# A change to a kernel

A Trainium2 kernel in raw Bass. Each change is traced through the code before it is run; then its result is given, and at the end why.

## The inputs

From the reference program:

~~~python
kernel_name = 'mk_gnn_resnorm_d4_gnn_r16_e42ae9'
~~~

The reference program's inputs, by name, type and shape:

~~~text
x: float32 [6250, 128]
src: int32 [100000]
dst: int32 [100000]
edge_attr_4: float32 [100000, 4]
edge_attr_8: float32 [100000, 8]
node_vec1: float32 [6250, 1]
L0_gnn_w_lin1_s: float32 [32, 32]
L0_gnn_w_lin1_v: float32 [32, 32]
L0_gnn_fc_w1: float32 [8, 64]
L0_gnn_fc_w2: float32 [64, 128]
L0_gnn_w_lin2_s: float32 [64, 32]
L0_gnn_w_lin2_v: float32 [64, 32]
L1_gnn_W0: float32 [128, 256]
L1_gnn_b0: float32 [256]
L1_gnn_W1: float32 [256, 256]
L1_gnn_b1: float32 [256]
L1_gnn_W2: float32 [256, 256]
L1_gnn_b2: float32 [256]
L1_gnn_W3: float32 [256, 128]
L1_gnn_b3: float32 [128]
L1_gnn_a0: float32 [1]
L1_gnn_a1: float32 [1]
L1_gnn_a2: float32 [1]
L1_gnn_g0: float32 [256]
L1_gnn_beta0: float32 [256]
L1_gnn_g1: float32 [256]
L1_gnn_beta1: float32 [256]
L1_gnn_g2: float32 [256]
L1_gnn_beta2: float32 [256]
L2_gnn_W_self: float32 [128, 128]
L2_gnn_b_self: float32 [128]
L2_gnn_W_neigh: float32 [128, 128]
L2_gnn_b_neigh: float32 [128]
L3_gnn_W_src: float32 [128, 128]
L3_gnn_W_dst: float32 [128, 128]
L3_gnn_att_src: float32 [2, 64]
L3_gnn_att_dst: float32 [2, 64]
L3_gnn_bias: float32 [128]
L3_gnn_prelu_w: float32 [128]
~~~

## The kernel

This version passes the check below. Parts that the changes do not touch are left out, as marked.

~~~python
import numpy as np
import concourse.bass as bass
from concourse import mybir
from contextlib import ExitStack
F32 = mybir.dt.float32
I32 = mybir.dt.int32
F16 = mybir.dt.float16
U32 = mybir.dt.uint32
ALU = mybir.AluOpType
ACT = mybir.ActivationFunctionType
AX = mybir.AxisListType
P = 128
N = 6250
E = 100000
D = 128
HID = 256
MUL = 32
NT = -(-N // P)
NB = NT + 1
# ... lines 20 to 22 left out
PADKEY = NT * P
G8 = 8
NG = 104
# ... lines 26 to 28 left out
SCG = TC // G8
REST = TC - SCG * G8
PW = 136
EV, SRC, LO = 128, 131, 132
AW = 260
GW = 260
EPS = 1e-5
SILU_NORM = 1.6791767923989418
NEG = -1.0e38
SEGT = 5
NSEG = NB // SEGT
HEADS, CH = 2, 64
# ... lines 41 to 43 left out
        self.sem, self.n = sem, 0
class Steps:
    def __init__(self, eng, count):
        self.eng, self.c, self.turn, self.per, self.k = eng, count, None, 0, 0
    def loop(self, turn, per):
        self.turn, self.per, self.k = turn, per, 0
# ... lines 50 to 52 left out
        self.turn = None
# ... lines 54 to 62 left out
    def wait(self, but=0):
        self.eng.wait_ge(self.c.sem, self.reached() - but)
class Chip:
    def __init__(self, nc, ctx):
        self.nc, self.ctx = nc, ctx
        sb = self.sb
        self.ps = ctx.enter_context(nc.psum_tensor("ps", [P, 8, 512], F32))
        self.ident = sb("ident", [P, P])
# ... lines 71 to 74 left out
        self.eps = sb("eps", [P, 1])
        self.x = sb("x", [P, NB, D])
        self.acc = sb("acc", [P, NB, AW])
        self.mv = sb("mv", [P, NB, 2])
        self.rstd = sb("rstd", [P, NB])
        self.dinv = sb("dinv", [P, NB])
        self.idx = {k: sb(f"index_{k}", [P, NCH], I32) for k in ("dst", "src")}
        self.lo = {k: sb(f"place_{k}", [P, NCH]) for k in ("dst", "src")}
        self.bin_of = {k: sb(f"bin_of_{k}", [1, NCH], I32) for k in ("dst", "src")}
        self.rows = sb("rows", [P, 2, G8, GW])
        self.hot = sb("hot", [P, 2, G8, P])
        self.pay = sb("pay", [P, 2, G8, PW])
        self.iota_c = self.hot[0:64, 0, :, :].rearrange("p j n -> p (j n)")[:, 0:NCH]
        sem = self.sem
# ... lines 89 to 94 left out
        self.store = sem("store_done")
# ... lines 96 to 101 left out
    def sb(self, name, shape, dt=F32):
        return self.ctx.enter_context(self.nc.sbuf_tensor(name, shape, dt))
    def sem(self, name):
        return Count(self.ctx.enter_context(self.nc.semaphore(name)))
# ... lines 106 to 108 left out
def tiles(ap, n, width):
    return ap.rearrange("(n p) f -> p n f", p=P)
# ... lines 111 to 147 left out
        def _(sp):
            sp.wait_ge(c.dve.sem, 2)
            for k in ("dst", "src"):
                sp.dma_start(s.key[k][:, 0:TC - 1], A[k + "_main"]).then_inc(s.keys_loaded.sem, 16)
                sp.dma_start(s.key[k][0:TAIL, TC - 1:TC], A[k + "_tail"]).then_inc(s.keys_loaded.sem, 16)
            sp.wait_ge(s.keys_loaded.sem, 64)
# ... lines 154 to 158 left out
    st = Steps(dve, c.dve)
# ... lines 160 to 189 left out
    for i, bank in enumerate((banks[3], banks[0])):
# ... lines 191 to 210 left out
    to, each = (s.pos_i, NCH) if k == "dst" else (pos, 1024)
    st(dve.scalar_tensor_tensor(to[:, :], s.run[:, :], float(each), s.mask[:, :], ALU.mult, ALU.add)).wait()
def sort_pe(c, s, pe, banks):
# ... lines 214 to 220 left out
    for i, bank in enumerate((banks[3], banks[0])):
        last = pe.matmul(c.ps[0:1, bank, 0:half], c.ones[0:NT, 0:1], s.past[0:NT, i * half:(i + 1) * half],
# ... lines 223 to 228 left out
    st = Steps(dve, c.dve)
# ... lines 230 to 232 left out
def sort_dst(c, A, s):
    nc = c.nc
    with nc.Block() as block:
        @block.vector
        def _(dve):
            sort_dve(c, s, dve, "dst", (4, 5, 6, 7))
            fields(c, s, dve, "src", "dst", s.fld[:, :, 4], s.fld[:, :, 5])
        @block.tensor
        def _(pe):
            sort_pe(c, s, pe, (4, 5, 6, 7))
        @block.sync
        def _(sp):
            sp.dma_start(s.attr[:, 0:TC - 1, :], A["ea4_main"]).then_inc(s.attr_loaded.sem, 16)
            sp.dma_start(s.attr[0:TAIL, TC - 1, :], A["ea4_tail"]).then_inc(s.attr_loaded.sem, 16)
            for dst, src in s.weights:
                sp.dma_start(dst, src).then_inc(c.load.sem, 16)
            sp.dma_start(c.x[:, 0:NT - 1, :], tiles(A["x"][0:(NT - 1) * P, :], NT - 1, D)).then_inc(c.load.sem, 16)
            sp.dma_start(c.x[0:LASTN, NT - 1, :], A["x"][(NT - 1) * P:N, :]).then_inc(c.load.sem, 16)
        @block.scalar
        def _(act):
            width = 2 * G8 * PW
            view = s.dst_rows.rearrange("(p j) w -> p (j w)", p=P)
            src = c.pay[:, :, :, :].rearrange("p h g w -> p (h g w)")
            with act.Fori(0, NG // 2) as i:
                act.dma_start(view[:, bass.ds(i * width, width)], src).then_inc(s.prefilled.sem, 16)
# ... lines 258 to 261 left out
def groups(eng, total, body, ahead=0, per=2):
# ... lines 263 to 271 left out
def after(i, h, by=1, per=2):
# ... lines 273 to 281 left out
def scatter_dst(c, A, s):
# ... lines 283 to 289 left out
    with nc.Block() as block:
        @block.sync
        def _(sp):
            def load(i, h, n):
                q = 2 * i + h
                width = G8 * P if n == G8 else E - SCG * G8 * P
                if not first(i):
                    sp.wait_ge(m.h_mm.sem, q * 2 - 2 + m.h_mm.n)
                sp.dma_start(s.ea8[:, h, 0:width], A["ea8"][:, at(q, G8 * P, 0, width)]).then_inc(m.ea[h].sem, 16)
            all_groups(sp, load)
        @block.tensor
        def _(pe):
            def mlp(i, h, n):
# ... lines 303 to 310 left out
                for b in range(2):
# ... lines 312 to 314 left out
                    for j in range(min(4, n - 4 * b)):
                        last = pe.matmul(c.ps[:, 2 + b, j * P:(j + 1) * P], s.hid[:, b, j * P:(j + 1) * P],
                                         s.fc2[:, :], start=True, stop=True)
                    last.then_inc(m.w_mm.sem, 1)
# ... lines 319 to 323 left out
            mlp(n0, 0, G8)
            mlp(n0, 1, REST)
        @block.vector
        def _(dve):
# ... lines 328 to 333 stand in the diff
        def _(act):
            def payload(i, h, n):
                q = 2 * i + h
                for b in range(2):
# ... lines 338 to 345 left out
                for b in range(2):
# ... lines 347 to 351 left out
                    for j in range(k):
                        last = nc.scalar.activation(to[:, j, :, 0, :], w4[:, j, :, 0, :], ACT.Copy,
                                                    scale=s.attr[:, at(q, G8, 4 * b + j, 1), 0])
                    last.then_inc(m.copied.sem, 1)
# ... lines 356 to 359 left out
        def _(pool):
            pool.wait_ge(s.prefilled.sem, s.prefilled.n)
            for q in range(SCG + 1):
                c.hold(pool, m.copied, m.copied.n + 2 * q + 2)
                for j in range(G8 if q < SCG else REST):
                    t = q * G8 + j
                    pool.indirect_dma_start(s.dst_rows, bass.IndirectOffsetOnAxis(ap=s.pos_i[:, t:t + 1], axis=0),
                                            c.pay[:, q % 2, j, :], None).then_inc(m.sc[q % 2].sem, 16)
            pool.wait_ge(m.sc[0].sem, m.sc[0].n + 16 * G8 * (n0 + 1))
            pool.wait_ge(m.sc[1].sem, m.sc[1].n + 16 * (G8 * n0 + REST))
# ... lines 370 to 380 left out
        def _(dve):
            st = Steps(dve, c.dve)
            st(dve.tensor_copy(s.kept_place, s.pos["src"]))
            st(dve.tensor_copy(s.kept_value, s.vsrc))
def split_src(c, s, dve):
    st = Steps(dve, c.dve)
# ... lines 387 to 396 left out
        def _(pool):
            pool.iota(s.wide, pattern=[[1, NCH]], base=0, channel_multiplier=0,
                      allow_small_or_imprecise_dtypes=True)
            pool.iota(s.narrow, pattern=[[1, P]], base=0, channel_multiplier=0,
                      allow_small_or_imprecise_dtypes=True)
def join_src(c, s, dve):
    v, st = c.nc.vector, Steps(dve, c.dve)
    st(v.tensor_copy(s.sum_i, s.sums[:, 1, :])).wait()
    st(v.tensor_scalar(s.sum_h, s.sum_i, 8, None, ALU.arith_shift_right))
    st(v.tensor_scalar(s.sum_i, s.sum_i, 255, None, ALU.bitwise_and)).wait()
    st(v.tensor_copy(s.sums[:, 1, :], s.sum_h))
    st(v.tensor_scalar(c.lo["src"][:, :], s.sum_i, -1.0, None, ALU.add)).wait()
    st(v.scalar_tensor_tensor(c.idx["src"][:, :], s.sums[:, 0, :], 4.0, s.sums[:, 1, :], ALU.mult, ALU.add))
def load_bins(c, eng, k, q):
    _, vals = c.nc.values_load_multi_w_load_instructions(
        c.bin_of[k][0:1, at(q, G8, 0, G8)], engines=[eng], min_val=0, max_val=NB - 1,
        skip_runtime_bounds_check_because="the sort makes them from 0 to NB - 1")
# ... lines 414 to 429 left out
def messages(c, s, table):
# ... lines 431 to 434 left out
    with nc.Block() as block:
        @block.sync
        def _(sp):
            def load(i, r):
                q = RING * i + r
                if not first(i):
                    c.hold(sp, c.mm, q * G8 + (c.mm.n - (RING - 1) * G8))
                    sp.wait_ge(m.kept.sem, q + (m.kept.n - RING + 1))
                sp.dma_start(s.pay4[:, r, :, :], rows3[:, at(q, G8, 0, G8), :]).then_inc(m.pay[r].sem, 16)
            groups(sp, NG, load, per=RING)
        @block.scalar
        def _(act):
# ... lines 447 to 453 left out
            def scaled(i, r):
# ... lines 455 to 460 left out
                for j in range(G8):
                    w13 = s.pay4[:, r, j, 0:P].rearrange("p (t u) -> p t u", t=4)[:, 1:4:2, :]
                    for a in range(3):
                        last = nc.scalar.activation(s.wev[:, r % 2, j, a, :, :], w13, ACT.Copy,
# ... lines 465 to 471 left out
        def _(pool):
            def ready(q):
                c.hold(pool, c.idx_ready, c.idx_ready.n + q + 1)
                if q >= RING:
                    c.hold(pool, m.prod, m.prod.n + 2 * (q - RING + 1))
            gather(c, pool, "dst", table, lambda q, j: rows_of(q % RING)[:, j, :], ready)
# ... lines 478 to 554 left out
def gather(c, pool, k, table, to, ready, size=G8, per=RING):
# ... lines 556 to 571 left out
def aggregate(c, s, k, table, width, used, columns=(0, 0), before=None):
# ... lines 573 to 604 left out
        def _(pool):
            def ready(q):
                if q >= 2 * RING:
                    c.hold(pool, c.mm, c.mm.n + (q - 2 * RING + 1) * half_group)
            to = lambda q, j: row_of(c, s, q // 2 % RING, (q % 2) * half_group + j, used)[:, 0:width]
            gather(c, pool, k, table, to, ready, half_group, 2 * RING)
# ... lines 611 to 670 left out
def node_product(c, s, feed, parts, part_width, products, steps, take):
# ... lines 672 to 679 left out
    with nc.Block() as block:
# ... lines 681 to 701 left out
        def _(pe):
            def turn(k, slot, free):
                if free:
                    pe.wait_ge(m.back.sem, k + (m.back.n - 1))
                c.hold(pe, m.fed, k + (m.fed.n + 1))
                for a in range(parts):
                    last = pe.transpose(c.ps[0:part_width, slot, a * P:(a + 1) * P],
                                        s.u[:, slot, a * part_width:(a + 1) * part_width], c.ident[:, :])
                last.then_inc(m.turned.sem, 1)
            def body(i):
                if first(i):
                    turn(0, 0, False)
                for slot in range(2):
# ... lines 715 to 720 left out
                    for a, w, lo, hi, start, stop in products:
                        last = pe.matmul(c.ps[:, 2 + slot, lo:hi], s.ut[0:part_width, slot, a * P:(a + 1) * P], w,
# ... lines 723 to 726 left out
        def _(dve):
            st = Steps(dve, c.dve)
            def body(i):
                st.loop(i, 2 * steps)
                for slot in range(2):
                    k = 2 * i + slot
                    dve.wait_ge(m.multiplied.sem, k + (m.multiplied.n + 1))
                    take(st, k, 2 + slot).then_inc(m.taken.sem, 1)
                assert st.k == st.per, (st.k, st.per)
            tiles_of(dve, body)
            st.end(NB // 2)
    for x in (m.fed, m.turned, m.back, m.multiplied, m.taken):
        x.n += NB
def one(k):
    return slice(k, k + 1) if isinstance(k, int) else bass.ds(k, 1)
def stats(c, s, st, k, ap):
    c.hold(st.eng, st.c, st.reached())
    return c.nc.vector.bn_stats(s.st6[:, one(k), :].rearrange("p a b -> p (a b)"), ap)
def moments(c, s, dve, width):
    v, st = c.nc.vector, Steps(dve, c.dve)
    me, ve, mo, vo = (s.st6[:, :, i] for i in (1, 2, 4, 5))
    mean, var = c.mv[:, :, 0], c.mv[:, :, 1]
# ... lines 749 to 755 left out
def seg(ap, g):
    return ap[:, g * SEGT:(g + 1) * SEGT]
def spread(col, width):
    return col.unsqueeze(2).broadcast_to([P, col.shape[1], width])
def over(row, n):
    return row.unsqueeze(1).broadcast_to([P, n, row.shape[1]])
def root(c, s, to, src, bias, width=None):
    nc = c.nc
    m = s.m
    with nc.Block() as block:
        @block.scalar
        def _(act):
            if width:
                act.wait_ge(m.moments.sem, m.moments.n + 1)
            nc.scalar.activation(to, src, ACT.Sqrt, bias=bias).then_inc(m.rooted.sem, 1)
        @block.vector
        def _(dve):
            if width:
                moments(c, s, dve, width)
                dve.wait_ge(c.dve.sem, c.dve.n)
                dve.sem_inc(m.moments.sem, 1)
            dve.wait_ge(m.rooted.sem, m.rooted.n + 1)
            Steps(dve, c.dve)(nc.vector.reciprocal(to, to))
    m.rooted.n += 1
    m.moments.n += bool(width)
def normalise(c, s, self_term=False, clear=False, table=None, out=None):
    nc = c.nc
    root(c, s, c.rstd[:, :], c.mv[:, :, 1], c.eps[:, 0:1], D)
    with nc.Block() as block:
        @block.vector
        def _(dve):
            st = Steps(dve, c.dve)
            for g in range(NSEG):
                x = seg(c.x, g)
                st(nc.vector.tensor_tensor(x, x, spread(seg(c.mv, g)[:, :, 0], D), ALU.subtract)).wait()
                last = nc.vector.tensor_tensor(x, x, spread(seg(c.rstd, g), D), ALU.mult)
                if self_term:
                    st(last).wait()
                    last = nc.vector.tensor_tensor(seg(c.acc, g)[:, :, 0:D], x, spread(seg(c.dinv, g), D), ALU.mult)
                last.then_inc(s.m.part.sem, 1)
# ... lines 796 to 798 left out
        def _(sp):
            for g in range(NSEG):
                sp.wait_ge(s.m.part.sem, s.m.part.n + g + 1)
                src = seg(c.acc, g)[:, :, 0:D] if self_term else seg(c.x, g)
                if out is None:
                    sp.dma_start(tiles(table, NB, D)[:, g * SEGT:(g + 1) * SEGT, :], src).then_inc(c.store.sem, 16)
                elif g < NSEG - 1:
                    sp.dma_start(tiles(out[0:(NSEG - 1) * SEGT * P, :], 0, 0)[:, g * SEGT:(g + 1) * SEGT, :], src
                                 ).then_inc(c.store.sem, 16)
                else:
                    full = NT - 1 - g * SEGT
                    sp.dma_start(tiles(out[g * SEGT * P:(NT - 1) * P, :], 0, 0), src[:, 0:full, :]).then_inc(c.store.sem, 16)
                    sp.dma_start(out[(NT - 1) * P:N, :], c.x[0:LASTN, NT - 1, :]).then_inc(c.store.sem, 16)
            sp.wait_ge(c.store.sem, c.store.n + 16 * (NSEG + (out is not None)))
    s.m.part.n += NSEG
    c.store.n += 16 * (NSEG + (out is not None))
def write_table(c, src, table, width):
    nc = c.nc
    with nc.Block() as block:
        @block.sync
        def _(sp):
            for g in range(NSEG):
                sp.dma_start(tiles(table, NB, width)[:, g * SEGT:(g + 1) * SEGT, :], seg(src, g)).then_inc(c.store.sem, 16)
            sp.wait_ge(c.store.sem, c.store.n + 16 * NSEG)
    c.store.n += 16 * NSEG
def clear_acc(c, value=0.0):
    nc = c.nc
    with nc.Block() as block:
# ... lines 827 to 889 stand in the diff
        st(c.nc.vector.bn_stats(s.st6[:, one(k), :].rearrange("p a b -> p (a b)"),
# ... lines 891 to 909 stand in the diff
        @block.vector
        def _(dve):
            st = Steps(dve, c.dve)
            two = lambda ap: ap.rearrange("p n (h u) -> p n h u", h=HEADS)
            sums = two(c.acc[:, :, 0:D + HEADS])
# ... lines 915 to 917 left out
            for g in range(0, NSEG, 2):
                one_of = lambda k: (seg(c.x, g + k), s.ex[:, k, :, 0:D], s.ex[:, k, :, D:2 * D])
                for k in range(2):
                    x, a, t = one_of(k)
                    st.wait(but=1)
# ... lines 923 to 925 left out
                for k in range(2):
                    x, a, t = one_of(k)
                    st.wait(but=1)
                    st(nc.vector.tensor_tensor(a, a, over(s.bias[:, :], SEGT), ALU.add))
                for k in range(2):
                    x, a, t = one_of(k)
                    st.wait(but=1)
                    st(nc.vector.scalar_tensor_tensor(t, a, 0.0, over(s.prelu[:, :], SEGT), ALU.min, ALU.mult))
                for k in range(2):
                    x, a, t = one_of(k)
                    st.wait(but=1)
                    st(nc.vector.scalar_tensor_tensor(a, a, 0.0, t, ALU.max, ALU.add))
                for k in range(2):
                    x, a, t = one_of(k)
                    st.wait(but=1)
# ... lines 941 to 943 left out
def bin_starts(c, s):
    nc = c.nc
    half = NCH // 2
    with nc.Block() as block:
        @block.vector
        def _(dve):
            st = Steps(dve, c.dve)
            st(nc.vector.tensor_copy(s.bin_row[0:1, :], c.bin_of["dst"][:, :])).wait()
            dve.sem_inc(s.m.fed.sem, 1)
            dve.wait_ge(s.m.turned.sem, s.m.turned.n + 1)
# ... lines 954 to 962 left out
        def _(pe):
            pe.wait_ge(s.m.fed.sem, s.m.fed.n + 1)
            for i in range(2):
                last = pe.matmul(c.ps[:, i, 0:half], c.ones[0:1, :], s.bin_row[0:1, i * half:(i + 1) * half],
                                 start=True, stop=True)
            last.then_inc(s.m.turned.sem, 1)
    s.m.fed.n += 1
    s.m.turned.n += 1
def attend(c, s, table):
    nc = c.nc
    m = s.m
    HW = CH + 1
    width = HEADS * HW
# ... lines 976 to 978 left out
    with nc.Block() as block:
        @block.scalar
        def _(act):
            def masked(i, r, b):
                q = RING * i + r
                if b == 0:
                    act.wait_ge(c.hot_ready.sem, q + (c.hot_ready.n + 1))
                    nc.scalar.activation(s.mask8[:, :, :], hot_of(r), ACT.Copy, scale=-1.0,
                                         bias=1.0).then_inc(m.masked.sem, 1)
# ... lines 988 to 992 left out
                for j in (2 * b, 2 * b + 1):
                    for a in range(HEADS):
                        last = nc.scalar.activation(s.hot_v[:, j, a, :], s.mask8[:, j, :], ACT.Identity,
                                                    bias=rows[:, j, a, CH:HW], scale=NEG)
                last.then_inc(m.scaled.sem, 1)
            def turned(i, r):
# ... lines 999 to 1024 left out
        def _(pool):
            def ready(q):
                if q >= RING:
                    c.hold(pool, m.weighted, m.weighted.n + q - RING + 1)
            gather(c, pool, "dst", table, lambda q, j: ring_rows(c, q % RING, width)[:, j, :], ready)
# ... lines 1030 to 1130 left out
        def _(pe):
            def turn(i, r, j):
                q = RING * i + r
                if j == 0:
                    pe.wait_ge(c.hot_ready.sem, q + (c.hot_ready.n + 1))
                    if not first(q):
                        pe.wait_ge(m.back.sem, q * 2 + m.back.n)
                last = pe.transpose(c.ps[:, 2 + j // 4, (j % 4) * P:(j % 4 + 1) * P], hot_of(r)[:, j, :],
                                    c.ident[:, :])
                if j % 4 == 3:
                    last.then_inc(m.turned.sem, 1)
            def flip(i, r):
                q = RING * i + r
                for b in range(4):
# ... lines 1145 to 1147 left out
                    for k in range(2 * HEADS):
                        last = pe.transpose(c.ps[:, b % 2, k * P:(k + 1) * P], s.hot_v[:, 2 * b + k // 2, k % 2, :],
                                            c.ident[:, :])
                    last.then_inc(m.flipped.sem, 1)
            def look_up(i, r):
                q = RING * i + r
                pe.wait_ge(m.maxed.sem, q + (m.maxed.n + 1))
                for b in range(2):
                    pe.wait_ge(m.back.sem, q * 2 + (m.back.n + b + 1))
                    for j in range(4 * b, 4 * b + 4):
                        last = pe.matmul(c.ps[:, 4, 4 * j:4 * j + 4], s.hot_t[:, j, :], s.nt8[:, j, :],
                                         start=True, stop=True)
                last.then_inc(m.looked.sem, 1)
            def product(i, r):
# ... lines 1162 to 1165 left out
                for j in range(G8):
                    before = j - 3 if j >= 3 else (-2, -1, -3)[j]
                    if not (first(q) and before < 0):
                        pe.wait_ge(c.added.sem, q * 2 * G8 + (c.added.n + 2 * before + 2))
# ... lines 1170 to 1190 left out
def prepare_weights(c, s):
    nc = c.nc
    v = nc.vector
    with nc.Block() as block:
        @block.sync
        def _(sp):
            sp.wait_ge(c.store.sem, c.store.n)
        @block.scalar
        def _(act):
            act.wait_ge(c.load.sem, c.load.n)
            nc.scalar.activation(s.sig[:, :], s.sig[:, :], ACT.Exp, scale=-1.0).then_inc(s.m.rooted.sem, 1)
        @block.vector
        def _(dve):
# ... lines 1204 to 1208 left out
            scale = 0.25 * (2 * MUL) ** -0.5
# ... lines 1210 to 1213 left out
            st(v.tensor_tensor(s.attw[:, 1, :], s.wdst[:, :], s.att[:, 1, :], ALU.mult)).wait()
            st(v.tensor_reduce(s.wg[:, D:D + 4], s.attw[:, :, :].rearrange("p a (h u) -> p (a h) u", h=HEADS),
                               AX.X, ALU.add))
            dve.wait_ge(s.m.rooted.sem, s.m.rooted.n + 1)
            st(v.tensor_scalar(s.sig[:, :], s.sig[:, :], 1.0, None, ALU.add)).wait()
            st(v.reciprocal(s.sig[:, :], s.sig[:, :])).wait()
            for l in range(3):
                w, a = s.w[l][:, :], s.sig[:, l:l + 1]
                st(v.tensor_scalar(w, w, a, None, ALU.mult))
                st(v.tensor_scalar(s.b[l][:, :], s.b[l][:, :], a, None, ALU.mult))
# ... lines 1224 to 1229 stand in the diff
    with ExitStack() as ctx:
        c = Chip(nc, ctx)
        s = Scratch()
        sb = c.sb
        flat = c.acc[:, :, :].rearrange("p n w -> p (n w)")
        at_ = [0]
        def lay(width, dt=F32):
            a = flat[:, at_[0]:at_[0] + width]
            at_[0] += width
# ... lines 1239 to 1242 left out
        s.binf, s.mask, s.run, s.one_row = (lay(TC) for _ in range(4))
# ... lines 1244 to 1254 left out
        s.base = {k: sb(f"base_{k}", [P, NB]) for k in ("dst", "src")}
        s.end_t = sb("end_t", [64, 1])
        s.past = c.hot[0:64, 1, :, :].rearrange("p j n -> p (j n)")[:, 0:NCH]
        s.hot_v = sb("hot_v", [P, G8, 3, P])
        s.prod = sb("prod", [P, G8, 4, 2 * MUL + 1])
        s.ex = s.hot_v[:, :, :, :].rearrange("p j a n -> p (j a n)")[:, 0:2 * SEGT * HID].rearrange(
            "p (g n w) -> p g n w", g=2, n=SEGT)
        s.hot_t = s.prod[:, :, :, :].rearrange("p j a n -> p (j a n)")[:, 0:G8 * P].rearrange("p (j n) -> p j n", j=G8)
        s.ea8 = s.hot_v[0:8, :, :, :].rearrange("p j a n -> p (j a n)")[:, 0:2 * G8 * P].rearrange(
            "p (h n) -> p h n", h=2)
        s.hid = s.prod[0:64, :, :, :].rearrange("p j a n -> p (j a n)")[:, 0:1024].rearrange("p (b n) -> p b n", b=2)
        s.wt = c.pay[:, 0, :, 0:D + HEADS]
        s.z = c.pay[:, 1, :, 0:HEADS]
        s.u = sb("u", [P, 2, HID])
        s.dot = s.u[:, :, :].rearrange("p a n -> p (a n)")[:, 0:4 * 3 * MUL].rearrange(
            "p (j a u) -> p j a u", j=4, a=3)
# ... lines 1271 to 1276 stand in the diff
        kept = c.pay[:, :, :, :].rearrange("p h j w -> p (h j w)")
        s.kept_place, s.kept_value = (kept[:, i * TC:(i + 1) * TC] for i in range(2))
        s.columns = fld[:, 0:4 * NCH].rearrange("p (k t) -> p k t", k=4)
        s.sums = fld[:, 0:2 * NCH].rearrange("p (k t) -> p k t", k=2)
        s.sum_i, s.sum_h = (fld[:, i * NCH:(i + 1) * NCH].bitcast(I32) for i in (2, 3))
# ... lines 1282 to 1284 left out
        s.col_i, s.col_h = (free[:, i * TC:(i + 1) * TC].bitcast(I32) for i in range(2))
# ... lines 1286 to 1294 left out
        s.factor = sb("factor", [P, 2, G8, HEADS])
        s.nt8 = sb("nt8", [P, G8, 2 * HEADS])
        s.mask8 = s.prod[:, :, :, :].rearrange("p j a n -> p (j a n)")[:, G8 * P:2 * G8 * P].rearrange(
            "p (j n) -> p j n", j=G8)
# ... lines 1299 to 1304 stand in the diff
        s.fc2 = sb("fc2", [64, P])
        s.lin2s = sb("lin2s", [2 * MUL, MUL])
        s.lin2v = sb("lin2v", [2 * MUL, MUL])
        s.w = [sb("w0", [P, HID]), sb("w1", [P, 2 * HID]), sb("w2", [P, 2 * HID])]
        s.w3 = sb("w3", [P, 2 * D])
        s.b = [sb(f"b{l}", [P, HID]) for l in range(3)]
        s.gain = [sb(f"gain{l}", [P, HID]) for l in range(3)]
        s.shift = [sb(f"shift{l}", [P, HID]) for l in range(3)]
        s.b3 = sb("b3", [P, D])
# ... lines 1314 to 1318 left out
        s.bias, s.prelu = sb("bias", [P, D]), sb("prelu", [P, D])
        two = lambda ap: ap.rearrange("(a p) n -> p a n", p=P)
        each = lambda ap: ap.partition_broadcast(P)
        halves = lambda t: t[:, :].rearrange("p (a n) -> p a n", a=2)
        s.weights = [(s.lin1[0:MUL, 0:MUL], A["L0_gnn_w_lin1_s"]),
# ... lines 1324 to 1335 left out
                     (s.bias[:, :], each(A["L3_gnn_bias"])), (s.prelu[:, :], each(A["L3_gnn_prelu_w"]))]
        for i in range(3):
            s.weights += [(s.lin1[MUL + i:P:3, MUL * (i + 1):MUL * (i + 2)], A["L0_gnn_w_lin1_v"]),
                          (s.b[i][:, :], each(A[f"L1_gnn_b{i}"])), (s.gain[i][:, :], each(A[f"L1_gnn_g{i}"])),
                          (s.shift[i][:, :], each(A[f"L1_gnn_beta{i}"])), (s.sig[:, i:i + 1], each(A[f"L1_gnn_a{i}"]))]
        dram = lambda name, shape: nc.dram_tensor(name, shape, F32, kind="Internal").ap()
# ... lines 1342 to 1348 stand in the diff
        s.keys_loaded = c.sem("keys_loaded")
        s.counted, s.summed, s.ended = c.sem("bins_counted"), c.sem("bins_summed"), c.sem("bins_ended")
        s.turned, s.passed, s.binned = c.sem("ends_turned"), c.sem("ends_passed"), c.sem("chunks_binned")
        m = s.m = Scratch()
# ... lines 1353 to 1369 left out
        m.turned = c.sem("tile_turned")
        m.back = c.sem("turned_tile_back")
        m.multiplied = c.sem("tile_multiplied")
        m.taken = c.sem("tile_taken")
        m.rooted = c.sem("root_taken")
        m.moments = c.sem("moments_ready")
        m.part = c.sem("segment_ready")
        m.centred = c.sem("segment_centred")
# ... lines 1378 to 1383 stand in the diff
        m.weighted = c.sem("rows_weighted")
        m.ea = [c.sem(f"edge_scalars_loaded_{h}") for h in range(2)]
        m.sc = [c.sem(f"rows_scattered_{h}") for h in range(2)]
        m.pay = [c.sem(f"payload_loaded_{r}") for r in range(4)]
        run(c, A, s, out, (t0, t1, t2, t3, t4, t5, t6), upto)
def run(c, A, s, out, tables, upto):
    nc = c.nc
    t0, t1, t2, t3, t4, t5, t6 = tables
    ps, acc, x = c.ps, c.acc, c.x
    v = nc.vector
    def flat(ap):
        return ap.rearrange("p a b -> p (a b)")
    def dump():
        with nc.Block() as block:
            @block.sync
            def _(sp):
                sp.dma_start(tiles(out[0:(NT - 1) * P, :], 0, 0), x[:, 0:NT - 1, :]).then_inc(c.store.sem, 16)
                sp.dma_start(out[(NT - 1) * P:N, :], x[0:LASTN, NT - 1, :]).then_inc(c.store.sem, 16)
                sp.wait_ge(c.store.sem, c.store.n + 32)
# ... lines 1403 to 1409 left out
    def take_rows(st, k, bank):
# ... lines 1411 to 1415 left out
        def _(dve):
            v.memset(acc[:, :, :], 0.0)
            Steps(dve, c.dve)(v.memset(s.prod[:, :, :, :], 1.0))
# ... lines 1419 to 1423 left out
    def take_msg(st, k, bank):
        xs = flat(x[:, one(k), 0:MUL])
        xv = flat(x[:, one(k), MUL:D]).rearrange("p (u i) -> p i u", i=3)
        st(v.tensor_tensor(xs, xs, ps[:, bank, 0:MUL], ALU.add))
        st(v.tensor_tensor(xv, xv, ps[:, bank, MUL:D].rearrange("p (i u) -> p i u", i=3), ALU.add))
        return stats(c, s, st, k, flat(x[:, one(k), :]))
    node_product(c, s, feed_msg, 4, 2 * MUL,
                 [(g, (s.lin2v if g else s.lin2s)[:, :], MUL * g, MUL * g + MUL, True, True) for g in range(4)],
                 2, take_msg)
# ... lines 1433 to 1466 stand in the diff
        @block.vector
        def _(dve):
            st = Steps(dve, c.dve)
            for r in range(2):
                st(v.memset(c.rows[:, :, :, r * (GW // 2) + D:r * (GW // 2) + D + 1], 1.0))
    aggregate(c, s, "src", t5, D, D + 1)
    with nc.Block() as block:
        @block.vector
        def _(dve):
            st = Steps(dve, c.dve)
            st(v.tensor_scalar(s.has[:, :], acc[:, :, D], 0.0, None, ALU.is_gt))
            st(v.tensor_scalar(s.rcnt[:, :], acc[:, :, D], 1.0, None, ALU.max)).wait()
            st(v.reciprocal(s.rcnt[:, :], s.rcnt[:, :]))
# ... lines 1480 to 1482 left out
    def take_mean(st, k, bank):
        t, y = s.ex[:, 0, 0, 0:D], flat(x[:, one(k), :])
        st(v.scalar_tensor_tensor(t, s.bneigh[:, :], s.has[:, one(k)], ps[:, bank, 0:D], ALU.mult, ALU.add)).wait()
# ... lines 1486 to 1490 left out
    normalise(c, s, table=t5)
# ... lines 1492 to 1503 left out
    normalise(c, s, out=out)
# ... lines 1505 to 1532 left out
~~~

## The check

Each version is built for the chip and then run in the instruction-level simulator with its race detector on. The run must end, and the outputs must be finite and agree with the reference within bounds. A version can fail by a data race, a semaphore race, a deadlock, NaN or inf, wrong values, a read of memory that it has not written, or a refusal by the build. The simulator fills memory that was never written with NaN and refuses most reads of bytes that still belong to an earlier tile.

## Change 1, to the kernel above

~~~diff
--- before.py
+++ after.py
@@ -328,6 +328,7 @@
             sort_dve(c, s, dve, "src", (4, 5, 6, 7))
             st = Steps(dve, c.dve)
             st(dve.tensor_copy(s.run[:, :], s.key["dst"][:, :])).wait()
+            st(dve.scalar_tensor_tensor(s.run[:, :], s.run[:, :], float(PADKEY), s.run[:, :], ALU.is_lt, ALU.mult)).wait()
             st(dve.scalar_tensor_tensor(s.vsrc, s.run[:, :], 256.0, s.lof["src"], ALU.mult, ALU.add)).wait()
             st(dve.tensor_scalar(s.vsrc, s.vsrc, 1.0, None, ALU.add))
         @block.scalar
@@ -827,63 +828,235 @@
         @block.vector
         def _(dve):
             Steps(dve, c.dve)(nc.vector.memset(c.acc[:, :, :], value))
-def conv_norm(c, s, l, table):
-    nc = c.nc
-    root(c, s, c.rstd[:, :], c.mv[:, :, 1], c.eps[:, 0:1], HID)
+CUTS = (0, 8, 16, 24, 32, 40, 46, NT)
+NCUT = len(CUTS) - 1
+def cut_of(k):
+    g = max(i for i in range(NCUT) if CUTS[i] <= k)
+    return g, k - CUTS[g]
+def due(k):
+    g, i = cut_of(k)
+    if g == 0:
+        return range(0)
+    n, of = CUTS[g + 1] - CUTS[g], CUTS[g] - CUTS[g - 1]
+    return range(CUTS[g - 1] + i * of // n, CUTS[g - 1] + (i + 1) * of // n)
+def turn_tiles(c, s, pe, of, parts, weights, width, slots):
     m = s.m
-    gain, shift = s.gain[l], s.shift[l]
-    with nc.Block() as block:
+    def turn(k):
+        if k >= 2:
+            pe.wait_ge(m.back.sem, m.back.n + k - 1)
+        for a in range(parts):
+            last = pe.transpose(c.ps[:, k % 2, a * P:(a + 1) * P], of(k)[:, a * P:(a + 1) * P], c.ident[:, :])
+        last.then_inc(m.turned.sem, 1)
+    turn(0)
+    turn(1)
+    for k in range(NT):
+        pe.wait_ge(m.back.sem, m.back.n + k + 1)
+        if k >= slots:
+            pe.wait_ge(m.taken.sem, m.taken.n + k - slots + 1)
+        for a in range(parts):
+            last = pe.matmul(c.ps[:, 2 + k % slots, 0:width], s.ut4[:, k % 4, a * P:(a + 1) * P],
+                             weights[:, a * width:(a + 1) * width], start=a == 0, stop=a == parts - 1)
+        last.then_inc(m.multiplied.sem, 1)
+        if k + 2 < NT:
+            turn(k + 2)
+def bring_back(c, s, act, k, width):
+    m = s.m
+    act.wait_ge(m.turned.sem, m.turned.n + k + 1)
+    if k >= 4:
+        act.wait_ge(m.multiplied.sem, m.multiplied.n + k - 3)
+    c.nc.scalar.activation(s.ut4[:, k % 4, 0:width], c.ps[:, k % 2, 0:width], ACT.Copy).then_inc(m.back.sem, 1)
+def cut_moments(c, s, st, g, width, sign=1.0):
+    v = c.nc.vector
+    t = slice(CUTS[g], CUTS[g + 1])
+    me, ve, mo, vo = (s.st6[:, t, i] for i in (1, 2, 4, 5))
+    mean, var = c.mv[:, t, 0], c.mv[:, t, 1]
+    st.wait()
+    st(v.tensor_tensor(mean, me, mo, ALU.add))
+    st(v.tensor_tensor(mo, me, mo, ALU.subtract))
+    st(v.tensor_tensor(var, ve, vo, ALU.add))
+    st.wait(but=1)
+    st(v.tensor_tensor(mo, mo, mo, ALU.mult))
+    st(v.tensor_scalar(mean, mean, 0.5 * sign, None, ALU.mult)).wait(but=1)
+    st(v.scalar_tensor_tensor(var, mo, 0.25 * width, var, ALU.mult, ALU.add)).wait()
+    v.tensor_scalar(var, var, 1.0 / width, EPS, ALU.mult, ALU.add).then_inc(s.m.moments.sem, 1)
+def cut_root(c, s, pool, g):
+    t = slice(CUTS[g], CUTS[g + 1])
+    pool.wait_ge(s.m.moments.sem, s.m.moments.n + g + 1)
+    pool.tensor_scalar(c.rstd[:, t], c.mv[:, t, 1], -0.5, None, ALU.pow).then_inc(s.m.rooted.sem, 1)
+def conv_glue(c, s, l, parts, table, slots):
+    nc = c.nc
+    v, m = nc.vector, s.m
+    node = lambda k: c.acc[:, k, 0:HID]
+    many = lambda g: c.acc[:, CUTS[g]:CUTS[g + 1], 0:HID]
+    power = lambda g: s.ex2[g % 2][:, 0:(CUTS[g + 1] - CUTS[g]) * HID].rearrange("p (n w) -> p n w", w=HID)
+    with nc.Block() as block:
+        @block.tensor
+        def _(pe):
+            turn_tiles(c, s, pe, node, parts, s.w[l], HID, slots)
+        @block.scalar
+        def _(act):
+            def powers(g):
+                act.wait_ge(m.shifted.sem, m.shifted.n + CUTS[g + 1])
+                if g >= 2:
+                    act.wait_ge(m.joined.sem, m.joined.n + g - 1)
+                nc.scalar.activation(power(g), many(g), ACT.Relu, scale=-1.0).then_inc(m.cut.sem, 1)
+                act.wait_ge(m.cut.sem, m.cut.n + g + 1)
+                nc.scalar.activation(power(g), power(g), ACT.Exp, scale=-1.0).then_inc(m.powered.sem, 1)
+            def scale(k):
+                g, i = cut_of(k)
+                if i == 0:
+                    act.wait_ge(m.joined.sem, m.joined.n + g + 1)
+                nc.scalar.activation(node(k), node(k), ACT.Identity, scale=c.dinv[:, k:k + 1],
+                                     bias=s.ndinv[:, k:k + 1]).then_inc(m.part.sem, 1)
+            for k in range(NT):
+                bring_back(c, s, act, k, parts * P)
+                g, i = cut_of(k)
+                if g >= 2 and i == 2:
+                    powers(g - 2)
+                if g >= 3:
+                    n, of = CUTS[g + 1] - CUTS[g], CUTS[g - 2] - CUTS[g - 3]
+                    for j in range(i * of // n, (i + 1) * of // n):
+                        scale(CUTS[g - 3] + j)
+            powers(NCUT - 2)
+            for k in range(CUTS[NCUT - 3], CUTS[NCUT - 1]):
+                scale(k)
+            powers(NCUT - 1)
+            for k in range(CUTS[NCUT - 1], NT):
+                scale(k)
         @block.vector
         def _(dve):
             st = Steps(dve, c.dve)
-            def finish(g):
-                a = seg(c.acc, g)[:, :, 0:HID]
+            def centred(k):
+                g, i = cut_of(k)
+                if i == 0:
+                    dve.wait_ge(m.moments.sem, m.moments.n + g + 1)
+                v.scalar_tensor_tensor(node(k), node(k), c.mv[:, k, 0:1], s.gain[l][:, :], ALU.subtract,
+                                       ALU.mult).then_inc(m.centred.sem, 1)
+            def shifted(k):
+                g, i = cut_of(k)
+                if i == 0:
+                    dve.wait_ge(m.rooted.sem, m.rooted.n + g + 1)
+                dve.wait_ge(m.centred.sem, m.centred.n + k + 1)
+                v.scalar_tensor_tensor(node(k), node(k), c.rstd[:, k:k + 1], s.shift[l][:, :], ALU.mult,
+                                       ALU.add).then_inc(m.shifted.sem, 1)
+            def join(g):
                 dve.wait_ge(m.powered.sem, m.powered.n + g + 1)
-                st(nc.vector.scalar_tensor_tensor(a, a, 0.0, s.ex[:, g % 2, :, :], ALU.max, ALU.add)).wait()
-                nc.vector.scalar_tensor_tensor(a, a, -1.0, spread(seg(c.dinv, g), HID), ALU.add,
-                                               ALU.mult).then_inc(m.part.sem, 1)
-            for g in range(NSEG):
-                a = seg(c.acc, g)[:, :, 0:HID]
-                st(nc.vector.tensor_tensor(a, a, spread(seg(c.mv, g)[:, :, 0], HID), ALU.subtract)).wait()
-                nc.vector.tensor_tensor(a, a, spread(seg(c.rstd, g), HID), ALU.mult).then_inc(m.centred.sem, 1)
-                if g:
-                    dve.wait_ge(m.shifted.sem, m.shifted.n + g)
-                    b = seg(c.acc, g - 1)[:, :, 0:HID]
-                    nc.vector.tensor_scalar(s.ex[:, (g - 1) % 2, :, :], b, 0.0, None, ALU.min).then_inc(m.cut.sem, 1)
-                if g >= 2:
-                    finish(g - 2)
-            dve.wait_ge(m.shifted.sem, m.shifted.n + NSEG)
-            b = seg(c.acc, NSEG - 1)[:, :, 0:HID]
-            nc.vector.tensor_scalar(s.ex[:, (NSEG - 1) % 2, :, :], b, 0.0, None, ALU.min).then_inc(m.cut.sem, 1)
-            finish(NSEG - 2)
-            finish(NSEG - 1)
+                v.scalar_tensor_tensor(many(g), many(g), 0.0, power(g), ALU.max, ALU.add).then_inc(m.joined.sem, 1)
+            def measure(k):
+                dve.wait_ge(m.taken.sem, m.taken.n + k + 1)
+                st(v.bn_stats(s.st6[:, k, :], node(k)))
+            for k in range(NT):
+                g, i = cut_of(k)
+                if i == 0 and g:
+                    measure(k - 1)
+                    cut_moments(c, s, st, g - 1, HID)
+                for j in due(k):
+                    centred(j)
+                dve.wait_ge(m.multiplied.sem, m.multiplied.n + k + 1)
+                v.scalar_tensor_tensor(node(k), c.ps[:, 2 + k % slots, 0:HID], c.dinv[:, k:k + 1], s.b[l][:, :],
+                                       ALU.mult, ALU.add).then_inc(m.taken.sem, 1)
+                for j in due(k):
+                    shifted(j)
+                if i:
+                    measure(k - 1)
+                if g >= 2 and k == CUTS[g + 1] - 1:
+                    join(g - 2)
+            measure(NT - 1)
+            cut_moments(c, s, st, NCUT - 1, HID)
+            for k in range(CUTS[NCUT - 1], NT):
+                centred(k)
+            for k in range(CUTS[NCUT - 1], NT):
+                shifted(k)
+            join(NCUT - 2)
+            join(NCUT - 1)
         @block.gpsimd
         def _(pool):
-            for g in range(NSEG):
-                a = seg(c.acc, g)[:, :, 0:HID]
-                pool.wait_ge(m.centred.sem, m.centred.n + g + 1)
-                pool.tensor_tensor(a, a, over(gain[:, :], SEGT), ALU.mult).then_inc(c.pool.sem, 1)
-                pool.wait_ge(c.pool.sem, c.pool.n + g + 1)
-                pool.tensor_tensor(a, a, over(shift[:, :], SEGT), ALU.add).then_inc(m.shifted.sem, 1)
+            for g in range(NCUT):
+                cut_root(c, s, pool, g)
+        @block.sync
+        def _(sp):
+            for g in range(NCUT):
+                sp.wait_ge(m.part.sem, m.part.n + CUTS[g + 1])
+                sp.dma_start(tiles(table, NB, HID)[:, CUTS[g]:CUTS[g + 1], :], many(g)).then_inc(c.store.sem, 16)
+            sp.wait_ge(c.store.sem, c.store.n + 16 * NCUT)
+    c.store.n += 16 * NCUT
+    for x in (m.turned, m.back, m.multiplied, m.taken, m.centred, m.shifted, m.part):
+        x.n += NT
+    for x in (m.cut, m.powered, m.joined, m.moments, m.rooted):
+        x.n += NCUT
+def residual_glue(c, s, table):
+    nc = c.nc
+    v, m = nc.vector, s.m
+    slots = 6
+    node = lambda k: c.x[:, k, :]
+    with nc.Block() as block:
+        @block.tensor
+        def _(pe):
+            turn_tiles(c, s, pe, lambda k: c.acc[:, k, 0:HID], 2, s.w3, D, slots)
         @block.scalar
         def _(act):
-            for g in range(NSEG):
-                act.wait_ge(m.cut.sem, m.cut.n + g + 1)
-                e = s.ex[:, g % 2, :, :]
-                nc.scalar.activation(e, e, ACT.Exp).then_inc(m.powered.sem, 1)
+            def normal(k):
+                g, i = cut_of(k)
+                if i == 0:
+                    act.wait_ge(m.centred.sem, m.centred.n + g + 1)
+                nc.scalar.activation(node(k), node(k), ACT.Identity, scale=c.rstd[:, k:k + 1],
+                                     bias=c.mv[:, k, 0:1]).then_inc(m.part.sem, 1)
+            for k in range(NT):
+                bring_back(c, s, act, k, HID)
+                g, i = cut_of(k)
+                if g >= 2:
+                    n, of = CUTS[g + 1] - CUTS[g], CUTS[g - 1] - CUTS[g - 2]
+                    for j in range(i * of // n, (i + 1) * of // n):
+                        normal(CUTS[g - 2] + j)
+            for k in range(CUTS[NCUT - 2], NT):
+                normal(k)
+        @block.vector
+        def _(dve):
+            st = Steps(dve, c.dve)
+            def measure(k):
+                dve.wait_ge(m.taken.sem, m.taken.n + k + 1)
+                st(v.bn_stats(s.st6[:, k, :], node(k)))
+            def biased(g):
+                x = c.x[:, CUTS[g]:CUTS[g + 1], :]
+                st(v.tensor_tensor(x, x, over(s.b3[:, :], CUTS[g + 1] - CUTS[g]), ALU.add))
+            biased(0)
+            for k in range(NT):
+                g, i = cut_of(k)
+                if i == 0 and g:
+                    measure(k - 1)
+                    cut_moments(c, s, st, g - 1, D, -1.0)
+                if i == 0:
+                    st.wait()
+                dve.wait_ge(m.multiplied.sem, m.multiplied.n + k + 1)
+                v.scalar_tensor_tensor(node(k), c.ps[:, 2 + k % slots, 0:D], c.dinv[:, k:k + 1], node(k),
+                                       ALU.mult, ALU.add).then_inc(m.taken.sem, 1)
+                if i:
+                    measure(k - 1)
+                if i == 1 and g + 1 < NCUT:
+                    biased(g + 1)
+            measure(NT - 1)
+            cut_moments(c, s, st, NCUT - 1, D, -1.0)
+        @block.gpsimd
+        def _(pool):
+            for g in range(NCUT):
+                pool.wait_ge(m.turned.sem, m.turned.n + CUTS[g + 1])
+                pool.memset(c.acc[:, CUTS[g]:CUTS[g + 1], :], 0.0)
+                cut_root(c, s, pool, g)
+                pool.wait_ge(m.rooted.sem, m.rooted.n + g + 1)
+                t = slice(CUTS[g], CUTS[g + 1])
+                pool.tensor_tensor(c.mv[:, t, 0], c.mv[:, t, 0], c.rstd[:, t], ALU.mult).then_inc(m.centred.sem, 1)
         @block.sync
         def _(sp):
-            if table is not None:
-                for g in range(NSEG):
-                    sp.wait_ge(m.part.sem, m.part.n + g + 1)
-                    sp.dma_start(tiles(table, NB, HID)[:, g * SEGT:(g + 1) * SEGT, :],
-                                 seg(c.acc, g)[:, :, 0:HID]).then_inc(c.store.sem, 16)
-                sp.wait_ge(c.store.sem, c.store.n + 16 * NSEG)
-    if table is not None:
-        c.store.n += 16 * NSEG
-    for x in (m.centred, m.shifted, m.cut, m.powered, m.part):
-        x.n += NSEG
-    c.pool.n += NSEG
+            for g in range(NCUT):
+                sp.wait_ge(m.part.sem, m.part.n + CUTS[g + 1])
+                sp.dma_start(tiles(table, NB, D)[:, CUTS[g]:CUTS[g + 1], :], c.x[:, CUTS[g]:CUTS[g + 1], :]
+                             ).then_inc(c.store.sem, 16)
+            sp.wait_ge(c.store.sem, c.store.n + 16 * NCUT)
+    c.store.n += 16 * NCUT
+    for x in (m.turned, m.back, m.multiplied, m.taken, m.part):
+        x.n += NT
+    for x in (m.centred, m.moments, m.rooted):
+        x.n += NCUT
 def tile_stats(c, s, dve, st):
     with dve.Fori(0, NB) as k:
         st.loop(k, 1)
@@ -891,19 +1064,6 @@
                                 c.x[:, one(k), :].rearrange("p a b -> p (a b)")))
     st.end(NB)
     st.wait()
-def add_gcn(c, s):
-    nc = c.nc
-    with nc.Block() as block:
-        @block.vector
-        def _(dve):
-            st = Steps(dve, c.dve)
-            for g in range(NSEG):
-                a, x = seg(c.acc, g)[:, :, 0:D], seg(c.x, g)
-                st(nc.vector.tensor_tensor(a, a, spread(seg(c.dinv, g), D), ALU.mult))
-                st(nc.vector.tensor_tensor(x, x, over(s.b3[:, :], SEGT), ALU.add)).wait()
-                st(nc.vector.tensor_tensor(x, x, a, ALU.add))
-            st.wait()
-            tile_stats(c, s, dve, st)
 def add_gat(c, s):
     nc = c.nc
     with nc.Block() as block:
@@ -1224,6 +1384,11 @@
     s.m.rooted.n += 1
 def degrees(c, s):
     root(c, s, c.dinv[:, :], c.acc[:, :, 2 * MUL], c.ones[:, 0:1])
+    with c.nc.Block() as block:
+        @block.vector
+        def _(dve):
+            dve.wait_ge(c.dve.sem, c.dve.n)
+            Steps(dve, c.dve)(c.nc.vector.tensor_scalar(s.ndinv[:, :], c.dinv[:, :], -1.0, None, ALU.mult))
 class Scratch:
     pass
 def gnn(nc, A, out, upto=None):
@@ -1271,6 +1436,9 @@
         s.wev = s.hot_v[:, :, :, :].rearrange("p j a n -> p (j a n)").rearrange(
             "p (h j a t u) -> p h j a t u", h=2, j=G8, a=3, t=2)
         s.ut = sb("ut", [P, 2, 4 * P])
+        s.ut4 = s.ut[:, :, :].rearrange("p a n -> p (a n)").rearrange("p (r n) -> p r n", r=4)
+        s.ex2 = (s.hot_v[:, :, :, :].rearrange("p j a n -> p (j a n)"),
+                 c.pay[:, :, :, :].rearrange("p h j w -> p (h j w)"))
         s.st6 = sb("st6", [P, NB, 6])
         fld = s.fld[:, :, :].rearrange("p t w -> p (t w)")
         s.new_bin, s.bin_all, s.bin_row = (fld[:, i * NCH:(i + 1) * NCH] for i in range(3))
@@ -1299,6 +1467,7 @@
         s.mx8 = sb("mx8", [P, G8, HEADS])
         s.nt = sb("nt", [P, NB, HEADS])
         s.rcnt = sb("rcnt", [P, NB])
+        s.ndinv = sb("ndinv", [P, NB])
         s.has = sb("has", [P, NB])
         s.lin1 = sb("lin1", [P, P])
         s.fc1 = sb("fc1", [8, 64])
@@ -1342,7 +1511,7 @@
         s.dst_rows = dram("dst_rows", (NCH * P, PW))
         t0, t1 = dram("table_lin1", (NB * P, D)), dram("table_gcn0", (NB * P, D))
         t2, t3 = dram("table_gcn1", (NB * P, HID)), dram("table_gcn2", (NB * P, HID))
-        t4, t5 = dram("table_gcn3", (NB * P, D)), dram("table_mean", (NB * P, D))
+        t4, t5 = dram("table_gcn3", (NB * P, HID)), dram("table_mean", (NB * P, D))
         t6 = dram("table_gat", (NB * P, D + HEADS))
         s.prefilled = c.sem("rows_prefilled")
         s.attr_loaded = c.sem("edge_vectors_loaded")
@@ -1378,6 +1547,7 @@
         m.shifted = c.sem("segment_shifted")
         m.cut = c.sem("segment_cut")
         m.powered = c.sem("exponential_taken")
+        m.joined = c.sem("segment_joined")
         m.reduced = c.sem("scores_reduced")
         m.looked = c.sem("node_scores_looked_up")
         m.scored = c.sem("edge_scores_ready")
@@ -1433,34 +1603,15 @@
     normalise(c, s, self_term=True, table=t1)
     if upto == 0:
         return dump()
-    def feed_scaled(width):
-        def feed(k, slot):
-            return nc.scalar.activation(s.u[:, slot, 0:width], flat(acc[:, one(k), 0:width]), ACT.Copy,
-                                        scale=c.dinv[:, one(k)])
-        return feed
-    def take_conv(l):
-        def take(st, k, bank):
-            y = flat(acc[:, one(k), 0:HID])
-            st(v.tensor_tensor(y, ps[:, bank, 0:HID], s.b[l][:, :], ALU.add))
-            return stats(c, s, st, k, y)
-        return take
     ranges(c, s)
     aggregate(c, s, "dst", t1, D, D, (0, 4), lambda dve: split_src(c, s, dve))
-    node_product(c, s, feed_scaled(D), 1, P, [(0, s.w[0][:, :], 0, HID, True, True)], 1, take_conv(0))
-    conv_norm(c, s, 0, t2)
-    for l, tin, tout in ((1, t2, t3), (2, t3, None)):
-        aggregate(c, s, "dst", tin, HID, HID, (NG * (4 if l == 1 else 6), 2))
-        node_product(c, s, feed_scaled(HID), 2, P,
-                     [(a, s.w[l][:, a * HID:(a + 1) * HID], 0, HID, a == 0, a == 1) for a in range(2)], 1, take_conv(l))
-        conv_norm(c, s, l, tout)
-    def feed_acc(k, slot):
-        return nc.scalar.activation(s.u[:, slot, :], flat(acc[:, one(k), 0:HID]), ACT.Copy)
-    node_product(c, s, feed_acc, 2, P, [(a, s.w3[:, a * D:(a + 1) * D], 0, D, a == 0, a == 1) for a in range(2)],
-                 0, take_rows)
-    write_table(c, acc[:, :, 0:D], t4, D)
-    aggregate(c, s, "dst", t4, D, D, before=lambda dve: join_src(c, s, dve))
-    add_gcn(c, s)
-    normalise(c, s, table=t5, clear=True)
+    conv_glue(c, s, 0, 1, t2, 2)
+    aggregate(c, s, "dst", t2, HID, HID, (NG * 4, 2))
+    conv_glue(c, s, 1, 2, t3, 2)
+    aggregate(c, s, "dst", t3, HID, HID, (NG * 6, 2))
+    conv_glue(c, s, 2, 2, t4, 6)
+    aggregate(c, s, "dst", t4, HID, HID, before=lambda dve: join_src(c, s, dve))
+    residual_glue(c, s, t5)
     if upto == 1:
         return dump()
     with nc.Block() as block:
~~~

### Trace

1. Hunks in order.
- Source sort: one added op on `s.run`, feeding `s.vsrc`.
- `conv_norm` replaced by `turn_tiles`, `bring_back`, `cut_moments`, `cut_root`, `conv_glue`, `residual_glue`: PSUM banks 0 to 7, `acc`, `x`, `mv`, `rstd`, `st6`, `ut4`, `ex2`, and the `m.*` counters.
- `add_gcn` removed.
- `degrees`: writes new `s.ndinv`.
- Views `s.ut4` and `s.ex2`; `ndinv` (200 bytes a partition); `t4` widened to HID; semaphore `m.joined`.
- Driver: glue calls replace `node_product`/`conv_norm`; the fourth aggregate is HID wide.

2. Added source op: `(run < PADKEY) * run`, in place. NT=49, so PADKEY=6272; padding becomes 0 and real keys stay. It waits for the copy before it, and the next op waits for it. The new tables write tiles 0 to 48 only, so an index of 6272 into `t5` would hit unwritten DRAM; this line removes it for "src". For "dst", the pad indices come from `fields` and the prefill out of `c.pay`; the lines of `fields` and the first filling of `c.pay` are left out, and the printed lines show no 6272 there.

3. Views. `ut` is 2*512=1024, so `ut4` is 4 by 256. A cut holds at most 8 tiles, 8*256=2048; `hot_v` gives 3072 and `pay` 2176. `pay` also held `kept_place` and `kept_value`. Does the glue overwrite them early? `split_src` runs in the first aggregate, before any glue, and `s.columns` has four arrays in `fld`; the body is left out, so nothing printed shows a later read of `kept`.

4. PE and ACT. turn(0), turn(1) fill banks 0, 1. turn(2) waits back>=1, so tile 0 has left bank 0. Matmul k waits back>=k+1 and writes bank 2+k%slots; with slots=2, k=2 waits taken>=1. bring_back(4) waits multiplied>=1 before reusing `ut4` slot 0; k=48 waits 45. The last turn is 48, issued after matmul 46. Bank sharing between PE, ACT and DVE is therefore guarded, as the Trainium skill's PSUM page demands by bank and quadrant. Slots 6 use banks 2 to 7. Could that erase column sums held in banks 4 to 7? Columns end with (NG*6, 2) before the slots=6 call, and `join_src` reads `s.sums` in SBUF; the copying lines are left out.

5. DVE in `conv_glue`. At k=8: measure(7), then `cut_moments(0)` starts with `st.wait()`, so all bn_stats have ended before centred writes node(0). In `cut_moments`, `but=1` after three ops leaves only the var sum outstanding; the next `but=1` leaves only the mean scaling; the final `.wait()` ends all. The last op then increments moments. The DRAIN warning on the Trainium skill's VectorE page about same-engine reads is met: each dependent read has a wait. The arithmetic is M2 plus width/4 times the squared mean difference, over width, plus EPS.

6. `due`: cut sizes are 8,8,8,8,8,6,3. In cut 5, i*8//6 covers 0 to 8; in cut 6, two per tile cover 6. Centred is issued in index order, so centred>=k+1 names tile k. shifted waits rooted, from the pool, which needs only moments.

7. Deadlock question: does join(g-2) at the end of cut g meet powers(g-2) at i==2? For g=6, k=48 is both. ACT at 48 does bring_back(48), then powers(4), needing shifted>=40, issued during cut 5. Scale of tile 24 at k=46 waits joined>=4; join(3) is at k=45, whose back is already given. The tail: powers(5) needs shifted 46 and joined>=4; scale 32 to 39 needs join(4), issued at k=48; scale 40 needs join(5), which needs powered 6. powers(6) needs shifted 49 and joined 5. join(6) follows. No cycle.

8. Power buffer reuse: powers(2) waits joined>=1, so join(0) has read buffer 0. Relu and exp are separated by a wait on `cut`. Value: max(a,0)+exp(-relu(-a)), then times dinv minus dinv, which equals the old formula. Matmul before scaling by dinv is linear, so that agrees too.

9. Counters: turned, back, multiplied, taken, centred, shifted, part rise 49 each; cut, powered, joined, moments, rooted 7 each. In the residual, centred rises once per cut, 7. Stores: 7 DMAs, 112. All match the additions.

10. `residual_glue`. biased(0) is followed by `st.wait()` at k=0; biased(1) is issued at k=1 and waited at k=8. taken adds PSUM times dinv to x; b3 and x are included as before. The pool memsets `acc` only after turned>=CUTS[g+1], so the transposes have read it. normal(k) waits centred, which follows rooted and moments, hence every bn_stats of the cut. The sign -1 mean times rstd is the right bias. The last range, 40 to 48, follows cut 4 in the loop.

11. Tile 49 is no longer cleared or normalised. Does it reach the output? `st6`, `mv` and `rstd` of tile 49 are rewritten by the later NB-wide `node_product`; `rcnt` takes a maximum with 1. `acc` keeps stale finite values, and `out` has only N rows.

12. Operands: the pool touches SBUF only, and `pow` there is an ordinary tensor_scalar; the Trainium skill does not say that the engine lacks it. ACT takes [P,1] scale and bias pointers, which the ScalarE page allows. `ndinv` is written in a later Block after a wait on `c.dve.n`, before any glue. `t4` at HID fits the store and gather widths. Space grows by 200 bytes.

13. Weighing: the waits, counts and values printed all hold. The riskiest new access is a gather of tables with tile 49 unwritten; for "src" it closes with the `ALU.is_lt, ALU.mult` line, while "dst" padding rests on unseen lines. The forecast is a pass.

Verdict before the run: it passes the check (chance of passing: 70 in 100).

### Result

The version was refused by the build.

~~~text
AssertionError: tensor_scalar on nc.gpsimd: op0=pow and op1=bypass must each be one of bypass, add, subtract, mult, max, min, is_equal, is_gt, is_ge, is_le, is_lt, the Pool engine's TENSOR_SCALAR op set (neuron-cc: NCC_IXCG966 "Instruction engine check failed (Pool)"; a bit-vector op pair is a Vector-engine-only form there, NCC_IBIR766). not_equal and the bit-vector ops run on nc.vector.tensor_scalar; divide, pow, mod and abs_max on neither engine's tensor_scalar
  line 1608, in run: conv_glue(c, s, 0, 1, t2, 2)
  line 972, in conv_glue: @block.gpsimd
  line 975, in _: cut_root(c, s, pool, g)
  line 885, in cut_root: pool.tensor_scalar(c.rstd[:, t], c.mv[:, t, 1], -0.5, None, ALU.pow).then_inc(s.m.rooted.sem, 1)
~~~

## Trying a fix

The message rejects `op0=pow` with `op1=bypass` on `nc.gpsimd` and adds that `pow` is on neither engine's `tensor_scalar`. The added `cut_root` asks for it: `pool.tensor_scalar(..., -0.5, None, ALU.pow)`. `conv_glue` reaches it first, at line 975, and `residual_glue` calls the same helper. Step 12 had allowed the op. A repair has to supply 1/sqrt(variance plus EPS) per cut. Moving `pow` to VectorE would meet the same refusal, so the pair that `root` already uses fits: an ACT `Sqrt`, then a VectorE `reciprocal`. The root has to sit where no engine waits in a circle. ACT takes it at the first tile of the next cut, after `bring_back`, because `moments` for the closed cut comes before the DVE waits for that tile's product. In the residual, the pool then has to wait for the reciprocal, not for `rooted`.

~~~diff
--- before.py
+++ after.py
@@ -880,8 +880,8 @@
     st(v.scalar_tensor_tensor(var, mo, 0.25 * width, var, ALU.mult, ALU.add)).wait()
     v.tensor_scalar(var, var, 1.0 / width, EPS, ALU.mult, ALU.add).then_inc(s.m.moments.sem, 1)
-def cut_root(c, s, pool, g):
+def cut_root(c, s, act, g):
     t = slice(CUTS[g], CUTS[g + 1])
-    pool.wait_ge(s.m.moments.sem, s.m.moments.n + g + 1)
-    pool.tensor_scalar(c.rstd[:, t], c.mv[:, t, 1], -0.5, None, ALU.pow).then_inc(s.m.rooted.sem, 1)
+    act.wait_ge(s.m.moments.sem, s.m.moments.n + g + 1)
+    c.nc.scalar.activation(c.rstd[:, t], c.mv[:, t, 1], ACT.Sqrt).then_inc(s.m.rooted.sem, 1)
 def conv_glue(c, s, l, parts, table, slots):
     nc = c.nc
@@ -912,4 +912,6 @@
                 bring_back(c, s, act, k, parts * P)
                 g, i = cut_of(k)
+                if i == 0 and g:
+                    cut_root(c, s, act, g - 1)
                 if g >= 2 and i == 2:
                     powers(g - 2)
@@ -918,4 +920,5 @@
                     for j in range(i * of // n, (i + 1) * of // n):
                         scale(CUTS[g - 3] + j)
+            cut_root(c, s, act, NCUT - 1)
             powers(NCUT - 2)
             for k in range(CUTS[NCUT - 3], CUTS[NCUT - 1]):
@@ -937,4 +940,6 @@
                 if i == 0:
                     dve.wait_ge(m.rooted.sem, m.rooted.n + g + 1)
+                    r = c.rstd[:, CUTS[g]:CUTS[g + 1]]
+                    st(v.reciprocal(r, r)).wait()
                 dve.wait_ge(m.centred.sem, m.centred.n + k + 1)
                 v.scalar_tensor_tensor(node(k), node(k), c.rstd[:, k:k + 1], s.shift[l][:, :], ALU.mult,
@@ -970,8 +975,4 @@
             join(NCUT - 2)
             join(NCUT - 1)
-        @block.gpsimd
-        def _(pool):
-            for g in range(NCUT):
-                cut_root(c, s, pool, g)
         @block.sync
         def _(sp):
@@ -1005,8 +1006,11 @@
                 bring_back(c, s, act, k, HID)
                 g, i = cut_of(k)
+                if i == 0 and g:
+                    cut_root(c, s, act, g - 1)
                 if g >= 2:
                     n, of = CUTS[g + 1] - CUTS[g], CUTS[g - 1] - CUTS[g - 2]
                     for j in range(i * of // n, (i + 1) * of // n):
                         normal(CUTS[g - 2] + j)
+            cut_root(c, s, act, NCUT - 1)
             for k in range(CUTS[NCUT - 2], NT):
                 normal(k)
@@ -1020,4 +1024,8 @@
                 x = c.x[:, CUTS[g]:CUTS[g + 1], :]
                 st(v.tensor_tensor(x, x, over(s.b3[:, :], CUTS[g + 1] - CUTS[g]), ALU.add))
+            def invert(g):
+                dve.wait_ge(m.rooted.sem, m.rooted.n + g + 1)
+                r = c.rstd[:, CUTS[g]:CUTS[g + 1]]
+                v.reciprocal(r, r).then_inc(m.joined.sem, 1)
             biased(0)
             for k in range(NT):
@@ -1033,8 +1041,11 @@
                 if i:
                     measure(k - 1)
+                if i == 1 and g:
+                    invert(g - 1)
                 if i == 1 and g + 1 < NCUT:
                     biased(g + 1)
             measure(NT - 1)
             cut_moments(c, s, st, NCUT - 1, D, -1.0)
+            invert(NCUT - 1)
         @block.gpsimd
         def _(pool):
@@ -1042,6 +1053,5 @@
                 pool.wait_ge(m.turned.sem, m.turned.n + CUTS[g + 1])
                 pool.memset(c.acc[:, CUTS[g]:CUTS[g + 1], :], 0.0)
-                cut_root(c, s, pool, g)
-                pool.wait_ge(m.rooted.sem, m.rooted.n + g + 1)
+                pool.wait_ge(m.joined.sem, m.joined.n + g + 1)
                 t = slice(CUTS[g], CUTS[g + 1])
                 pool.tensor_tensor(c.mv[:, t, 0], c.mv[:, t, 0], c.rstd[:, t], ALU.mult).then_inc(m.centred.sem, 1)
@@ -1056,5 +1066,5 @@
     for x in (m.turned, m.back, m.multiplied, m.taken, m.part):
         x.n += NT
-    for x in (m.centred, m.moments, m.rooted):
+    for x in (m.centred, m.moments, m.rooted, m.joined):
         x.n += NCUT
 def tile_stats(c, s, dve, st):
~~~

No `pow` is left, and both replacement ops already appear in `root`. `moments`, `rooted` and, in the residual, `joined` rise 7 times each, as the totals say. The new ACT wait follows `bring_back` of the same tile, so PE and DVE can go on, and the tail root precedes the last shifts. No space is added. What remains is a fault that the build error hid, most of all the unwritten tile 49 in the gathers, or a wait order in left-out helpers. A pass is more likely than not. Chance of passing: 72 in 100.

The patched version passed the check.

The run confirms that the patched version builds and agrees with the reference; it was not run on a chip. The patch cures the fault for the check, in `residual_glue` as well. It gives up the root on the pool, and with it the vector engine's freedom from a `reciprocal` for each cut; ACT now takes a `Sqrt` between its other work. No run tested the `joined` handover in the residual alone.

## Why change 1 failed

The deciding rule comes from the message: a Pool `tensor_scalar` takes only a listed set of ops in both places, and `pow` is outside it. Before the change these lines were protected because `root` split the work, with `ACT.Sqrt` on ScalarE and `nc.vector.reciprocal` on VectorE, so no `tensor_scalar` printed there had to take a power.

On a chip. The build refuses this version, so no program exists and nothing reaches a chip.

The trace in hindsight. Step 12 went wrong where it says "`pow` there is an ordinary tensor_scalar". It took a new op as allowed because no rule against it was at hand. The op and the engine stand together in one added line, and no printed pool instruction of the kernel before the change used `pow`. That made the pairing unproven and should have left the step open, with a refusal as its risk.

Step 11 claims that tile 49's `st6`, `mv` and `rstd` "are rewritten by the later NB-wide `node_product`". The printed `stats` rewrites only `st6`; `mv` follows in `moments` and `rstd` in `root`. Step 13 names the gather of tables with tile 49 unwritten as the riskiest access. The patched version keeps those narrower stores and passes.

To carry over. When a change moves an operation to another engine, check the ALU op itself against that engine's instruction, not only the memory it touches: `pow` is accepted in neither the Pool nor the Vector engine's `tensor_scalar`.
